# Attention0: the next layer's normalisation statistics split per tile and spread through the tile loop

A Trainium2 kernel in raw Bass, reviewed for correctness before it was run.

## The reference

~~~python
import numpy as np
import jax
import jax.numpy as jnp
def _softmax(x, axis=-1):
    return jax.nn.softmax(x, axis=axis)
def _gelu(x):
    return jax.nn.gelu(x, approximate=True)
def _silu(x):
    return jax.nn.silu(x)
def _sigmoid(x):
    return jax.nn.sigmoid(x)
def _layernorm(x, axis=-1, eps=1e-05):
    m = jnp.mean(x, axis=axis, keepdims=True)
    v = jnp.var(x, axis=axis, keepdims=True)
    return (x - m) / jnp.sqrt(v + eps)
def _scatter_add(tgt, idx, src, axis=0):
    return tgt.at[idx].add(src)
def _segment_sum(src, seg, n):
    return jax.ops.segment_sum(src, seg, n)
kernel_name = 'mk_macaron_d2_jaxref_r8_b19262'
def setup_inputs(seed: int=0):
    np.random.seed(seed)
    _w = jnp.asarray
    def _L0_attn_setup():
        import jax, jax.numpy as jnp
        import numpy as np
        H = 256
        Q_RANK = 32
        SCALE = float(np.sqrt(Q_RANK))
        key = jax.random.key(seed)
        k_x, k_s, k_a, k_o, k_b = jax.random.split(key, 5)
        B, L = (4, 512)
        x = jax.random.normal(k_x, (B, L, H), dtype=jnp.float32)
        Ws = jax.random.normal(k_s, (H, Q_RANK), dtype=jnp.float32) / np.sqrt(H)
        Wa = jax.random.normal(k_a, (H, Q_RANK), dtype=jnp.float32) / np.sqrt(H)
        Wo = jax.random.normal(k_o, (H, H), dtype=jnp.float32) / np.sqrt(H)
        bo = jax.random.normal(k_b, (H,), dtype=jnp.float32) * 0.01
        return {'x': x, 'Ws': Ws, 'Wa': Wa, 'Wo': Wo, 'bo': bo}
    _L0_attn_in = _L0_attn_setup()
    def _L0_ffn_setup():
        import jax, jax.numpy as jnp
        import numpy as np
        B, S, H = (1, 256, 256)
        E, K, I = (16, 4, 176)
        IS = 352
        CAP = 128
        key = jax.random.key(seed)
        ks = jax.random.split(key, 8)
        sc = 0.02
        return {'hidden_states': jax.random.normal(ks[0], (B, S, H), jnp.float32), 'gate_w': jax.random.normal(ks[1], (E, H), jnp.float32) * sc, 'w_gate': jax.random.normal(ks[2], (E, H, I), jnp.float32) * sc, 'w_up': jax.random.normal(ks[3], (E, H, I), jnp.float32) * sc, 'w_down': jax.random.normal(ks[4], (E, I, H), jnp.float32) * sc, 'sw_gate': jax.random.normal(ks[5], (H, IS), jnp.float32) * sc, 'sw_up': jax.random.normal(ks[6], (H, IS), jnp.float32) * sc, 'sw_down': jax.random.normal(ks[7], (IS, H), jnp.float32) * sc}
    _L0_ffn_in = _L0_ffn_setup()
    def _L1_attn_setup():
        import jax, jax.numpy as jnp
        import numpy as np
        DIM = 256
        NUM_HEADS = 16
        HEAD_DIM = 128
        T_LEN = 256
        W_MAX = 1.0
        def _init_linear(key, out_f, in_f):
            std = 0.5 * in_f ** (-0.5)
            bound = 3.0 ** 0.5 * std
            return jax.random.uniform(key, (out_f, in_f), jnp.float32, -bound, bound)
        def _rope_tables(T, dh, dtype):
            af = (1.0 / 1024.0) ** jnp.linspace(0.0, 1.0, dh // 4, dtype=jnp.float32)
            af = jnp.concatenate([af, jnp.zeros(dh // 4, jnp.float32)])
            theta = jnp.arange(T, dtype=jnp.float32)[:, None] * af[None, :]
            return (jnp.cos(theta), jnp.sin(theta))
        def _apply_rope(x_BTHD, cos, sin):
            x = x_BTHD.astype(jnp.float32)
            x1, x2 = jnp.split(x, 2, axis=-1)
            c = cos[None, :, None, :]
            s = sin[None, :, None, :]
            y1 = x1 * c + x2 * s
            y2 = -x1 * s + x2 * c
            return jnp.concatenate([y1, y2], axis=-1).astype(x_BTHD.dtype)
        key = jax.random.key(seed)
        kx, kq, kk, kv, ko = jax.random.split(key, 5)
        hdim = NUM_HEADS * HEAD_DIM
        return {'x': jax.random.normal(kx, (1, T_LEN, DIM), jnp.float32), 'Wq': _init_linear(kq, hdim, DIM), 'Wk': _init_linear(kk, hdim, DIM), 'Wv': _init_linear(kv, hdim, DIM), 'Wo': _init_linear(ko, DIM, hdim)}
    _L1_attn_in = _L1_attn_setup()
    def _L1_ffn_setup():
        import jax, jax.numpy as jnp
        import numpy as np
        HIDDEN = 256
        INTER = 704
        B, S = (2, 256)
        def _ternary(key, shape):
            return jax.random.randint(key, shape, -1, 2).astype(jnp.float32)
        key = jax.random.key(seed)
        ks = jax.random.split(key, 7)
        x = jax.random.normal(ks[0], (B, S, HIDDEN), dtype=jnp.float32)
        gate_w = _ternary(ks[1], (INTER, HIDDEN))
        up_w = _ternary(ks[2], (INTER, HIDDEN))
        down_w = _ternary(ks[3], (HIDDEN, INTER))
        gate_s = jax.random.uniform(ks[4], (INTER,), minval=0.01, maxval=0.1, dtype=jnp.float32)
        up_s = jax.random.uniform(ks[5], (INTER,), minval=0.01, maxval=0.1, dtype=jnp.float32)
        down_s = jax.random.uniform(ks[6], (HIDDEN,), minval=0.01, maxval=0.1, dtype=jnp.float32)
        return {'x': x, 'gate_w': gate_w, 'up_w': up_w, 'down_w': down_w, 'gate_s': gate_s, 'up_s': up_s, 'down_s': down_s}
    _L1_ffn_in = _L1_ffn_setup()
    _d = {'L0_attn_x': _L0_attn_in['x'], 'L0_attn_Ws': _L0_attn_in['Ws'], 'L0_attn_Wa': _L0_attn_in['Wa'], 'L0_attn_Wo': _L0_attn_in['Wo'], 'L0_attn_bo': _L0_attn_in['bo'], 'L0_ffn_gate_w': _L0_ffn_in['gate_w'], 'L0_ffn_w_gate': _L0_ffn_in['w_gate'], 'L0_ffn_w_up': _L0_ffn_in['w_up'], 'L0_ffn_w_down': _L0_ffn_in['w_down'], 'L0_ffn_sw_gate': _L0_ffn_in['sw_gate'], 'L0_ffn_sw_up': _L0_ffn_in['sw_up'], 'L0_ffn_sw_down': _L0_ffn_in['sw_down'], 'L1_attn_Wq': _L1_attn_in['Wq'], 'L1_attn_Wk': _L1_attn_in['Wk'], 'L1_attn_Wv': _L1_attn_in['Wv'], 'L1_attn_Wo': _L1_attn_in['Wo'], 'L1_ffn_gate_w': _L1_ffn_in['gate_w'], 'L1_ffn_up_w': _L1_ffn_in['up_w'], 'L1_ffn_down_w': _L1_ffn_in['down_w'], 'L1_ffn_gate_s': _L1_ffn_in['gate_s'], 'L1_ffn_up_s': _L1_ffn_in['up_s'], 'L1_ffn_down_s': _L1_ffn_in['down_s']}
    _x0 = _d['L0_attn_x']
    _d['L0_attn_x'] = jax.random.normal(jax.random.fold_in(jax.random.key(seed), 1), (1, 2048, 256), dtype=_x0.dtype)
    del _x0
    return _d
def reference(L0_attn_x, L0_attn_Ws, L0_attn_Wa, L0_attn_Wo, L0_attn_bo, L0_ffn_gate_w, L0_ffn_w_gate, L0_ffn_w_up, L0_ffn_w_down, L0_ffn_sw_gate, L0_ffn_sw_up, L0_ffn_sw_down, L1_attn_Wq, L1_attn_Wk, L1_attn_Wv, L1_attn_Wo, L1_ffn_gate_w, L1_ffn_up_w, L1_ffn_down_w, L1_ffn_gate_s, L1_ffn_up_s, L1_ffn_down_s):
    def _L0_attn_ref(x, Ws, Wa, Wo, bo):
        import jax, jax.numpy as jnp
        import numpy as np
        H = 256
        Q_RANK = 32
        SCALE = float(np.sqrt(Q_RANK))
        B, L, _ = x.shape
        state = jnp.einsum('blh,hr->blr', x, Ws)
        action = jnp.einsum('blh,hr->blr', x, Wa)
        q_values = jnp.einsum('bir,bjr->bij', state, action) / SCALE
        causal = jnp.tril(jnp.ones((L, L), dtype=bool))
        q_values = jnp.where(causal, q_values, -jnp.inf)
        weights = jax.nn.softmax(q_values, axis=-1)
        out = jnp.einsum('bij,bjh->bih', weights, x)
        return jnp.einsum('bih,ho->bio', out, Wo.T) + bo
    def _L0_ffn_ref(hidden_states, gate_w, w_gate, w_up, w_down, sw_gate, sw_up, sw_down):
        import jax, jax.numpy as jnp
        import numpy as np
        B, S, H = (1, 256, 256)
        E, K, I = (16, 4, 176)
        IS = 352
        CAP = 128
        b, s, h = hidden_states.shape
        x = hidden_states.reshape(-1, h)
        T = x.shape[0]
        scores = jax.nn.softmax(x @ gate_w.T, axis=-1)
        topk_w, topk_i = jax.lax.top_k(scores, K)
        topk_w = topk_w / (topk_w.sum(-1, keepdims=True) + 1e-20)
        flat_i = topk_i.reshape(-1)
        flat_w = topk_w.reshape(-1)
        order = jnp.argsort(flat_i)
        se = flat_i[order]
        counts = jax.ops.segment_sum(jnp.ones_like(flat_i), flat_i, num_segments=E)
        starts = jnp.cumsum(counts) - counts
        rank = jnp.arange(T * K) - starts[se]
        tok = order // K
        slot = jnp.where(rank < CAP, rank, CAP)
        buf = jnp.full((E, CAP + 1), T, dtype=jnp.int32).at[se, slot].set(tok)[:, :CAP]
        wbuf = jnp.zeros((E, CAP + 1), x.dtype).at[se, slot].set(flat_w[order])[:, :CAP]
        xpad = jnp.concatenate([x, jnp.zeros((1, h), x.dtype)], axis=0)
        xg = xpad[buf]
        gact = jax.nn.silu(jnp.einsum('ech,ehi->eci', xg, w_gate))
        mid = gact * jnp.einsum('ech,ehi->eci', xg, w_up)
        eout = jnp.einsum('eci,eih->ech', mid, w_down) * wbuf[..., None]
        y = jnp.zeros((T + 1, h), x.dtype).at[buf.reshape(-1)].add(eout.reshape(-1, h))[:T]
        shared = jax.nn.silu(x @ sw_gate) * (x @ sw_up) @ sw_down
        return (y + shared).reshape(b, s, h)
    def _L1_attn_ref(x, Wq, Wk, Wv, Wo):
        import jax, jax.numpy as jnp
        import numpy as np
        DIM = 256
        NUM_HEADS = 16
        HEAD_DIM = 128
        T_LEN = 256
        W_MAX = 1.0
        def _init_linear(key, out_f, in_f):
            std = 0.5 * in_f ** (-0.5)
            bound = 3.0 ** 0.5 * std
            return jax.random.uniform(key, (out_f, in_f), jnp.float32, -bound, bound)
        def _rope_tables(T, dh, dtype):
            af = (1.0 / 1024.0) ** jnp.linspace(0.0, 1.0, dh // 4, dtype=jnp.float32)
            af = jnp.concatenate([af, jnp.zeros(dh // 4, jnp.float32)])
            theta = jnp.arange(T, dtype=jnp.float32)[:, None] * af[None, :]
            return (jnp.cos(theta), jnp.sin(theta))
        def _apply_rope(x_BTHD, cos, sin):
            x = x_BTHD.astype(jnp.float32)
            x1, x2 = jnp.split(x, 2, axis=-1)
            c = cos[None, :, None, :]
            s = sin[None, :, None, :]
            y1 = x1 * c + x2 * s
            y2 = -x1 * s + x2 * c
            return jnp.concatenate([y1, y2], axis=-1).astype(x_BTHD.dtype)
        B, T, _ = x.shape
        H, Dh = (NUM_HEADS, HEAD_DIM)
        scale = Dh ** 0.5 / W_MAX ** 2 / Dh
        q = (x @ Wq.T).reshape(B, T, H, Dh)
        k = (x @ Wk.T).reshape(B, T, H, Dh)
        v = (x @ Wv.T).reshape(B, T, H, Dh)
        cos, sin = _rope_tables(T, Dh, x.dtype)
        q = _apply_rope(q, cos, sin)
        k = _apply_rope(k, cos, sin)
        scores = jnp.einsum('bthd,bshd->bhts', q, k) * scale
        causal = jnp.tril(jnp.ones((T, T), bool))
        scores = jnp.where(causal[None, None], scores, -jnp.inf)
        attn = jax.nn.softmax(scores, axis=-1)
        y = jnp.einsum('bhts,bshd->bthd', attn, v).reshape(B, T, H * Dh)
        return y / 3.0 @ Wo.T
    def _L1_ffn_ref(x, gate_w, up_w, down_w, gate_s, up_s, down_s):
        import jax, jax.numpy as jnp
        import numpy as np
        HIDDEN = 256
        INTER = 704
        B, S = (2, 256)
        def _ternary(key, shape):
            return jax.random.randint(key, shape, -1, 2).astype(jnp.float32)
        b, s, h = x.shape
        xf = x.reshape(b * s, h)
        g = jnp.einsum('th,ih->ti', xf, gate_w) * gate_s
        u = jnp.einsum('th,ih->ti', xf, up_w) * up_s
        hdn = jax.nn.silu(g) * u
        out = jnp.einsum('ti,hi->th', hdn, down_w) * down_s
        return out.reshape(b, s, -1)
    x = L0_attn_x
    x = x + 0.5 * _L0_ffn_ref(_layernorm(x, axis=-1), L0_ffn_gate_w, L0_ffn_w_gate, L0_ffn_w_up, L0_ffn_w_down, L0_ffn_sw_gate, L0_ffn_sw_up, L0_ffn_sw_down)
    x = x + _L0_attn_ref(_layernorm(x, axis=-1), L0_attn_Ws, L0_attn_Wa, L0_attn_Wo, L0_attn_bo)
    x = x + 0.5 * _L0_ffn_ref(_layernorm(x, axis=-1), L0_ffn_gate_w, L0_ffn_w_gate, L0_ffn_w_up, L0_ffn_w_down, L0_ffn_sw_gate, L0_ffn_sw_up, L0_ffn_sw_down)
    x = x + 0.5 * _L1_ffn_ref(_layernorm(x, axis=-1), L1_ffn_gate_w, L1_ffn_up_w, L1_ffn_down_w, L1_ffn_gate_s, L1_ffn_up_s, L1_ffn_down_s)
    x = x + _L1_attn_ref(_layernorm(x, axis=-1), L1_attn_Wq, L1_attn_Wk, L1_attn_Wv, L1_attn_Wo)
    x = x + 0.5 * _L1_ffn_ref(_layernorm(x, axis=-1), L1_ffn_gate_w, L1_ffn_up_w, L1_ffn_down_w, L1_ffn_gate_s, L1_ffn_up_s, L1_ffn_down_s)
    return x
_drawn_inputs = setup_inputs
def setup_inputs(seed=0):
    import zlib
    import numpy as np
    out = dict(_drawn_inputs(seed))
    spreads = {}
    factors = {'L0_attn_bo': 5.252,
     'L0_ffn_gate_w': 8.0,
     'L0_ffn_w_gate': 8.0,
     'L0_ffn_w_up': 8.0,
     'L0_ffn_w_down': 8.0,
     'L1_attn_Wq': 8.0,
     'L1_attn_Wk': 8.0,
     'L1_attn_Wv': 7.71,
     'L1_attn_Wo': 7.697}
    for name, (base, spread) in spreads.items():
        noise = np.random.default_rng([zlib.crc32(name.encode()), seed]).standard_normal(out[name].shape)
        drawn = base * np.exp(spread * noise) if base else spread * noise
        out[name] = jnp.asarray(drawn.astype(out[name].dtype))
    for name, factor in factors.items():
        out[name] = (out[name] * factor).astype(out[name].dtype)
    return out
~~~

## The kernel before

This version passed the check below.

Parts that the change does not touch are left out, as marked.

~~~python
import itertools
from contextlib import ExitStack
import numpy as np
import concourse.bass as bass
from concourse import mybir
from concourse.alu_op_type import AluOpType as ALU
F32 = mybir.dt.float32
F32R = mybir.dt.float32r
BF16 = mybir.dt.bfloat16
I32 = mybir.dt.int32
U32 = mybir.dt.uint32
ACT = mybir.ActivationFunctionType
AX = mybir.AxisListType
P = 128
H = 256
HK = H // P
T = 2048
NT = T // P
CH = 512
NCH = T // CH
BANK = 512
EPS = 1e-5
NE, TOPK, CAP = 16, 4, 128
I0 = 176
I0P = 256
IK = I0P // P
IS = 352
ISM = 3
R0 = 32
NH, DH = 16, 128
G = NT // 2
I1 = 704
I1M = 6
NEG = -1e30
class Signal:
    def __init__(self, nc, stack, name, step=1):
        self.sem, self.step = stack.enter_context(nc.semaphore(name)), step
        self.total, self.after = 0, {}
        self.one = self.sem, step
    def plan(self, keys):
        for key in keys:
            self.total += self.step
            self.after[key] = self.total
    def __getitem__(self, key):
        return self.sem, self.after[key]
def as_f32(ap):
    return ap.bitcast(F32)
class Core:
    def __init__(self, nc, stack, src):
        self.nc, self.stack, self.src, self.rooms_made, self.flags = nc, stack, src, 0, {}
        sb = lambda name, shape, dt: stack.enter_context(nc.sbuf_tensor("sb_" + name, shape, dt))
# ... lines 52 to 58 left out
        self.xn_rows = nc.dram_tensor("xn_rows", (T + CAP, H + NE), F32).ap()
        self.y_rows = [nc.dram_tensor(f"y_rows{b}", (T + CAP, H), F32).ap() for b in range(2)]
    def late_rooms(self, stack):
        sb = lambda name, shape, dt=F32: stack.enter_context(self.nc.sbuf_tensor("late_" + name, shape, dt))
# ... lines 63 to 65 left out
    def flag(self, name, step=1):
        if name not in self.flags:
            self.flags[name] = Signal(self.nc, self.stack, name, step)
        assert self.flags[name].step == step
        return self.flags[name]
    def loads(self, name):
# ... lines 72 to 76 left out
    def rooms(self, stack):
        self.rooms_made += 1
        tag = f"phase{self.rooms_made}_"
        return (lambda name, shape, dt=F32: stack.enter_context(self.nc.sbuf_tensor(tag + name, shape, dt)),
                lambda name, shape, dt=F32: stack.enter_context(self.nc.psum_tensor(tag + name, shape, dt)))
def run(core, stage):
    with core.nc.Block() as block:
# ... lines 84 to 87 left out
        block.sync(stage.sp)
def products(pe, out, left_hi, left_lo, rights, first=True, last=True):
    n = len(rights)
    for c, (r_hi, r_lo) in enumerate(rights):
        pe.matmul(out, left_hi[c], r_hi, start=first and c == 0, stop=False)
        pe.matmul(out, left_hi[c], r_lo, start=False, stop=False)
        done = pe.matmul(out, left_lo[c], r_hi, start=False, stop=last and c == n - 1)
    return done
class ChunkNorm:
    def __init__(self, core, sb, tag, chunks, banks=None, xn=None, add_y=False, keep_rows=False, first=False, after=None, by_act={}, quick=(), groups=None, like=None):
        self.core, self.tag, self.chunks, self.banks = core, tag, tuple(chunks), banks
        self.by_act = {c: by_act.get(c, 2) for c in self.chunks}
        flag = lambda what: core.flag(("ln_" if like is None else "ln_next_") + what)
        self.add_y, self.keep_rows, self.first, self.after, self.quick = add_y, keep_rows, first, after, quick
        self.groups = {chunks[0]: chunks for chunks in groups or [(c,) for c in self.chunks]}
        self.group = {c: g for g, chunks in self.groups.items() for c in chunks}
        if like is None:
            self.xn = sb("ln_xn", [P, NT, H])[:] if xn is None else xn
            self.stats, self.mv = sb("ln_stats", [P, NT, 6]), sb("ln_mv", [P, NT, 2])
            self.var, self.rstd, self.tmp, self.shift = (sb(f"ln_{n}", [P, NT]) for n in ("var", "rstd", "tmp", "shift"))
        else:
            self.xn, self.stats, self.mv = like.xn if xn is None else xn, like.stats, like.mv
            self.var, self.rstd, self.tmp, self.shift = like.var, like.rstd, like.tmp, like.shift
        self.room = self.xn.shape[1]
        self.x_in = [core.loads(f"{'y' if add_y else 'x'}_in{c}") for c in range(NCH)]
        for c in self.chunks:
            if first:
                self.x_in[c].plan([tag])
        keys = [(tag, c) for c in self.chunks]
        self.measured, self.powered, self.step, self.exact = flag("measured"), flag("powered"), flag("step"), core.flag("ln_exact")
        self.normed_v, self.normed_a = flag("normed_v"), flag("normed_a")
        self.measured.plan([(*key, n) for key in keys for n in range(2)])
        self.step.plan([(tag, g, n) for g in self.groups for n in range(2 if g in quick else 7)])
        self.exact.plan([(tag, g, n) for g in self.groups if g in quick for n in (2, 3, 5)])
        self.powered.plan([(tag, g) for g in self.groups])
        self.normed_v.plan([key for key in keys if self.by_act[key[1]] < 4])
        self.normed_a.plan([key for key in keys if self.by_act[key[1]]])
        self.turned, self.hi, self.lo = flag("turned"), flag("hi"), flag("lo")
        for s in (self.turned, self.hi, self.lo):
            s.plan([(*key, k) for key in keys for k in range(HK)])
        self.rows_out = core.loads("xn_out")
        if keep_rows:
            self.rows_out.plan(keys)
    def wait_rows(self, engine, c):
        if self.by_act[c] < 4:
            engine.wait_ge(*self.normed_v[self.tag, c])
        if self.by_act[c]:
            engine.wait_ge(*self.normed_a[self.tag, c])
    def sp_store(self, sp):
        rows = self.core.xn_rows[0:T, 0:H].rearrange("(t p) h -> p t h", p=P)
        for c in self.chunks:
            self.wait_rows(sp, c)
            if c - 1 in self.chunks:
                sp.wait_ge(*self.rows_out[self.tag, c - 1])
            sp.dma_start(rows[:, 4 * c:4 * c + 4, :], self.xn[:, 4 * c % self.room:4 * c % self.room + 4, :]).then_inc(*self.rows_out.one)
    def dve_stats(self, dve, c):
        key, tiles = (self.tag, c), range(4 * c, 4 * c + 4)
        if self.first or self.add_y:
            dve.wait_ge(*self.x_in[c][self.tag])
        if self.after:
            dve.wait_ge(*self.after(c))
        for t in tiles:
            done = dve.bn_stats(self.stats[:, t, :], self.core.x[:, t, :])
        done.then_inc(*self.measured.one)
        dve.wait_ge(*self.measured[(*key, 0)])
        for t in tiles:
            done = dve.bn_aggr(self.mv[:, t, :], self.stats[:, t, :])
        done.then_inc(*self.measured.one)
    def tiles(self, g):
        return slice(4 * self.groups[g][0], 4 * self.groups[g][-1] + 4)
    def pool_inverse(self, pool, c):
        tag, tiles = self.tag, self.tiles(c)
        var, rstd, tmp, shift = (a[:, tiles] for a in (self.var, self.rstd, self.tmp, self.shift))
        pool.wait_ge(*self.measured[tag, self.groups[c][-1], 1])
        pool.tensor_scalar(var, self.mv[:, tiles, 1], EPS, None, ALU.add).then_inc(*self.step.one)
        pool.wait_ge(*self.step[tag, c, 0])
        pool.tensor_tensor(rstd, var, self.core.half[:, 0:tiles.stop - tiles.start], ALU.pow).then_inc(*self.step.one)
        if c in self.quick:
            return
        pool.wait_ge(*self.step[tag, c, 1])
        pool.tensor_tensor(tmp, rstd, rstd, ALU.mult).then_inc(*self.step.one)
        pool.wait_ge(*self.step[tag, c, 2])
        pool.tensor_tensor(tmp, tmp, var, ALU.mult).then_inc(*self.step.one)
        pool.wait_ge(*self.step[tag, c, 3])
        pool.tensor_scalar(tmp, tmp, -0.5, 1.5, ALU.mult, ALU.add).then_inc(*self.step.one)
        pool.wait_ge(*self.step[tag, c, 4])
        pool.tensor_tensor(rstd, rstd, tmp, ALU.mult).then_inc(*self.step.one)
        pool.wait_ge(*self.step[tag, c, 5])
        pool.tensor_tensor(tmp, self.mv[:, tiles, 0], rstd, ALU.mult).then_inc(*self.step.one)
        pool.wait_ge(*self.step[tag, c, 6])
        pool.tensor_scalar(shift, tmp, -1.0, None, ALU.mult).then_inc(*self.powered.one)
    def dve_inverse(self, dve, c):
        tag, tiles = self.tag, self.tiles(c)
        var, rstd, tmp = (a[:, tiles] for a in (self.var, self.rstd, self.tmp))
        dve.wait_ge(*self.step[tag, c, 1])
        dve.tensor_tensor(tmp, rstd, rstd, ALU.mult).then_inc(*self.exact.one)
# ... lines 184 to 187 left out
        dve.wait_ge(*self.exact[tag, c, 5])
        dve.scalar_tensor_tensor(self.shift[:, tiles], self.mv[:, tiles, 0], -1.0, rstd, ALU.mult, ALU.mult).then_inc(*self.powered.one)
    def wait_room(self, engine, c):
        if (old := c - self.room // 4) in self.chunks:
# ... lines 192 to 228 left out
class Start:
    def __init__(self, core):
        self.core = core
        self.x_in = [core.loads(f"x_in{c}") for c in range(NCH)]
        self.constants = core.loads("constants_in")
        self.constants.plan(["ident", "ident_b", "mask_b"])
    def sp_x(self, sp, chunks):
        core = self.core
        rows = core.src["x"].rearrange("(t p) h -> p t h", p=P)
        for c in chunks:
            sp.dma_start(core.x[:, 4 * c:4 * c + 4, :], rows[:, 4 * c:4 * c + 4, :]).then_inc(*self.x_in[c].one)
    def sp_constants(self, sp):
        core, src = self.core, self.core.src
# ... lines 242 to 245 left out
class Kept:
    def __init__(self, core, stack):
        sb = lambda name, shape, dt=F32: stack.enter_context(core.nc.sbuf_tensor("kept_" + name, shape, dt))
# ... lines 249 to 253 left out
        self.row_id, self.base = sb("row_id", [P, 1]), sb("base", [P, 1])
        self.tiles = sb("tiles", [P, NT, NE], BF16)
        self.minor, self.same = sb("minor", [P, NE]), sb("same", [P, P // NE, NE])
class Routed:
    SLOTS, FETCHED = 4, 6
    AMONG, BEHIND = 6, 11
    def __init__(self, core, stack, tag, then, kept, start=None, ahead=()):
# ... lines 261 to 293 left out
        self.out = sb("out", [P, 4, H])
        mine = [c for c in range(NCH) if c not in ahead]
        self.norm = ChunkNorm(core, sb, tag, mine, keep_rows=True, first=start is not None, quick=mine)
        sig = lambda what: core.flag("routed_" + what)
        self.order = self.plan_order()
# ... lines 299 to 362 left out
    def plan_order(self):
        shared = []
        for q in range(NCH * ISM):
            shared.append([("gate", q)] + ([("round", q - 1)] if q else []))
            shared.append([("up", q)] + ([("round", q)] if q == NCH * ISM - 1 else []))
            if q % ISM == 0 and q:
                shared.append([("sums", q // ISM - 1, 0)])
            if q % ISM == (0 if q < NCH * ISM - ISM else ISM - 1) and q >= ISM:
                shared.append([("sums", min(q // ISM, NCH - 1) - 1, 1)])
        shared += [[("sums", NCH - 1, half)] for half in range(2)]
        order = []
        def fill(count):
            for _ in range(min(count, len(shared))):
                order.extend(shared.pop(0))
        fill(2)
        order.append(shared[0].pop(0))
        rest = shared.pop(0)
        fill(1)
        shared[0] += rest
        order += [("rank",), ("mark_rows",)]
        fill(2)
        order.append(("mark_low", 0))
        fill(1)
        order.append(("mark_low", 1))
        fill(1)
        order += [("mark_tiles", 0), ("mark_tiles", 1)]
        fill(2)
        order += [("find", 0), ("find", 1), ("weights",)]
        fill(1)
        order.append(("mask",))
        fill(1)
        order += [("pick",), *(("fetch", n) for n in range(self.FETCHED))]
# ... lines 395 to 790 left out
    def dve_constants(self, dve):
# ... lines 792 to 796 left out
        dve.wait_ge(*self.consts_in[self.tag, 2])
        dve.tensor_scalar(self.kept.tiles[:], self.tile_id[:].unsqueeze(2).broadcast_to([P, NT, NE]), NT + 1.0, float(P), ALU.add, ALU.mult)
        self.link(dve, dve.tensor_scalar(self.kept.base[:], self.kept.row_id[:], float(T + P), None, ALU.add))
    def dve_weigh_tokens(self, dve):
# ... lines 801 to 859 left out
GROWN = ((0, 0), (0, 1), (1, 0), (1, 1), (0, 2), (1, 2), (0, 3), (1, 3))
# ... lines 861 to 866 left out
KEEP = 3
COVER = 29
LAG = 1
class Softmax:
# ... lines 871 to 889 left out
    def lay_out(self, order):
        for step in order:
            if step[0] == "score":
                self.place[step[1:]] = len(self.place)
            if step[0] in self.RING:
                self.ring_use[step] = len(self.users)
                self.users.append(step)
        chunks = list(self.place)
        self.scored.plan(chunks)
        self.peaked.plan(chunks)
        self.old_chunk = {key: chunks[n - 4] if n >= 4 else None for n, key in enumerate(chunks)}
        tiles = [step[1:] for step in order if step[0] == "exp"]
        self.biased.plan(step[1:] for step in order if step[0] == "peak")
        self.p_done.plan((*key, c) for key in tiles for c in self.chunks(key[1]))
        inverted = [step[1:] for step in order if step[0] == "invert"]
        self.summed.plan(key for key in inverted if key[1] >= 4)
        self.inverse.plan(inverted)
        turns = [step[1:] for step in order if step[0] == "turn"]
        for s in (self.turned, self.t_hi, self.t_lo):
            s.plan(turns)
        self.old_tile = {key: tiles[n - 2] if n >= 2 else None for n, key in enumerate(tiles)}
    def bank(self, key):
        return self.place[key] % 4
# ... lines 913 to 956 left out
    def dve_invert(self, dve, key, slot, old_use):
        h, t = key
        inv, n = self.inv[:, slot, t:t + 1], t // 4 + 1
        dve.wait_ge(*self.p_done[h, t, t // 4])
        if old_use is not None:
            dve.wait_ge(*old_use)
        if n > 1:
# ... lines 964 to 972 left out
        bank, place = self.ring_bank(("turn", *key)), self.bank(key)
        pe.wait_ge(*self.p_done[key])
        self.pe_ring_wait(pe, ("turn", *key))
        for j in range(self.blocks(t, b)):
            done = pe.transpose(bank[:, j * P:(j + 1) * P], self.p[:, (4 * place + j) * P:(4 * place + j + 1) * P], self.core.ident[:])
        done.then_inc(*self.turned.one)
    def turn_views(self, key):
        h, t, b = key
        n, buf = self.blocks(t, b), (t // 2) % 2
        where = (slice(None), slice(4 * b, 4 * b + n), slice((t % 2) * P, (t % 2 + 1) * P))
        value = self.ring_bank(("turn", *key))[:, 0:n * P].rearrange("p (a b) -> p a b", b=P)
        return self.pt_hi[buf][where], self.pt_lo[buf][where], value
    def act_turn(self, act, key, old_use):
        hi, lo, value = self.turn_views(key)
        act.wait_ge(*self.turned[key])
        if old_use is not None:
            act.wait_ge(*old_use)
        act.activation(hi, value, ACT.Copy).then_inc(*self.t_hi.one)
    def dve_turn(self, dve, key):
        hi, lo, value = self.turn_views(key)
        dve.wait_ge(*self.t_hi[key])
        dve.tensor_tensor(lo, value, as_f32(hi), ALU.subtract).then_inc(*self.t_lo.one)
class Attention0(Softmax):
    RING = ("flip", "state", "action", "values", "turn", "next_flip")
    NEXT = {12: [("next_stats", 0)], 13: [("next_rows", 0), ("next_stats", 1)], 14: [("next_flip", 0), ("next_rows", 1), ("next_stats", 2)],
            15: [("next_flip", 1), ("next_rows", 2)], 16: [("next_flip", 2)]}
    IDLE = {("flip", 0, 0): 22, ("state", 0): 6, ("score", 0, 0, 0): 9, ("score", 0, 1, 0): 5}
    def __init__(self, core, stack, tag, then, add_y=False):
        super().__init__(core, stack, "attn")
        self.tag = tag
        sb = self.sb
        self.names = ("ws", "wa", "wo0")
        self.w_hi, self.w_lo = ({n: sb(part + n, [P, HK, w], F32R) for n, w in zip(self.names, (P, P, H))} for part in ("hi_", "lo_"))
        self.raw = {n: self.p[:, at:at + HK * w].rearrange("p (k w) -> p k w", k=HK) for n, at, w in zip(self.names, (1024, 1280, 1536), (P, P, H))}
        self.bo = sb("bo", [P, H])
        self.s4, self.a4 = sb("s4", [P, T], F32R), sb("a4", [P, T], F32R)
        self.v_hi, self.v_lo = sb("v_hi", [P, NT, H], F32R), sb("v_lo", [P, NT, H], F32R)
        self.norm = ChunkNorm(core, sb, tag, range(NCH), add_y=add_y, quick=(0,), groups=((0,), (1, 2), (3,)),
                              xn=sb("ln_xn", [P, NT // 2, H])[:])
        self.weights_in = {n: core.loads("attn0_in_" + n) for n in (*self.names, "bo")}
        for s in self.weights_in.values():
            s.plan([tag])
        self.weight_hi, self.weight_lo = core.flag("attn0_w_hi"), core.flag("attn0_w_lo")
        for s in (self.weight_hi, self.weight_lo):
            s.plan(self.names)
        sig = lambda what: core.flag(f"attn_{what}")
        self.added = sig("added")
        self.added.plan(range(NT))
        self.next = ChunkNorm(core, sb, then, range(NCH - 1), after=lambda c: self.added[4 * c + 3], like=self.norm,
                              by_act={c: 4 for c in range(NCH)}, keep_rows=True)
        self.order = self.plan_order()
        self.lay_out(self.order)
        self.projected, self.rounded, self.rest = sig("projected"), sig("rounded"), sig("rest")
        steps = [step for step in self.order if step[0] in ("state", "action")]
        for s in (self.projected, self.rounded, self.rest):
            s.plan(steps)
        self.valued, self.v_hi_done, self.v_lo_done = sig("valued"), sig("v_hi"), sig("v_lo")
        for s in (self.valued, self.v_hi_done, self.v_lo_done):
            s.plan(step[1] for step in self.order if step[0] == "values")
        self.weighed, self.biased_x = sig("pv"), sig("out")
        self.weighed.plan(step[1:] for step in self.order if step[0] == "pv")
        self.biased_x.plan(range(NCH))
    def plan_order(self):
        project = lambda c: [("flip", c, 0), ("flip", c, 1), ("state", c), ("action", c)]
        order = [("stats", 0), ("inverse", 0), ("grow", 5), ("grow", 6), ("rows", 0), *project(0)[:2], ("weights", "ws"),
                 ("weights", "wa"), *project(0)[2:], ("stats", 1), ("weights", "wo0"), ("stats", 2), ("inverse", 1), ("grow", 7),
                 ("score", 0, 0, 0), ("peak", 0, 0), ("exp", 0, 0)]
        for t in range(NT + 1):
            nc = t // 4 + 1
            if nc < NCH and t % 4 == 0:
                order.append(("rows", nc))
            if t == 4:
                order += [("stats", 3), ("inverse", 3)]
            late = [(what, c, *k) for what, c in self.NEXT.get(t, ()) for k in (((0,), (1,)) if what == "next_flip" else ((),))]
            if t < NT:
                order += late
            if nc < NCH and t % 4 == 1:
                order += project(nc)[:2]
            if nc < NCH and t % 4 == 2:
                order += project(nc)[2:]
            if t < NT and t % 2 == 0:
                order.append(("values", t // 2))
            work = [("pv", t - 1, j) for j in range(t)]
            more = t + 1 if t + 1 < NT else None
            lag = LAG if t > 2 else 0
            steps = 0 if t == NT else max(t // 4 + lag, (more or 0) // 4) + 1
            early = max(0, len(work) - COVER // 4)
            for b in range(steps):
                if more and b <= more // 4:
                    order.append(("score", 0, more, b))
                    if b == more // 4:
                        order.append(("peak", 0, more))
                if 0 <= b - lag <= t // 4:
                    order.append(("turn", 0, t, b - lag))
                while work and t - len(work) < early * (b + 1) // steps:
                    order.append(work.pop(0))
            if more:
                order.append(("exp", 0, more))
            if t < NT:
                order.append(("invert", 0, t))
            if t == NT:
                work[8:8] = late
            order += work
        return order
    def ring_read(self, step):
        if step[0] == "turn":
            return self.t_lo[step[1:]]
        if step[0] == "flip":
            return self.norm.lo[(self.tag, *step[1:])]
        if step[0] == "next_flip":
            return self.next.lo[(self.next.tag, *step[1:])]
        return self.v_lo_done[step[1]] if step[0] == "values" else self.rest[step]
    def old_pt(self, t, b):
        return self.weighed[t - 4, min(4 * b + 3, t - 4)] if t >= 4 and 4 * b <= t - 4 else None
    def scale(self, name):
        return float(R0) ** -0.5 if name == "ws" else 1.0
    def projection(self, what):
        return ("ws", self.s4, ((64, 128),)) if what == "state" else ("wa", self.a4, ((32, 64), (96, 128)))
    def sp(self, sp):
        for name in self.names:
            sp.dma_start(self.raw[name], self.core.src[name]).then_inc(*self.weights_in[name].one)
        sp.dma_start(self.bo[:], self.core.src["bo"].partition_broadcast(P)).then_inc(*self.weights_in["bo"].one)
        self.next.sp_store(sp)
        sp.wait_ge(*self.next.rows_out[self.next.tag, NCH - 2])
    def pool(self, pool):
        for step in self.order:
            if step[0] == "inverse":
                self.norm.pool_inverse(pool, step[1])
            elif step[0] == "next_stats":
                self.next.pool_inverse(pool, step[1])
            elif step[0] == "grow":
                pool_grow(self.core, pool, self.tag, *GROWN[step[1]])
            elif step[0] == "rows":
                c = step[1]
                pool.wait_ge(*self.weights_in["bo"][self.tag])
                x = self.core.x[:, 4 * c:4 * c + 4, :]
                pool.wait_ge(*self.norm.normed_v[self.tag, c])
                pool.wait_ge(*self.norm.normed_a[self.tag, c])
                pool.tensor_tensor(x, x, self.bo[:].unsqueeze(1).broadcast_to([P, 4, H]), ALU.add).then_inc(*self.biased_x.one)
    def pe(self, pe):
        core = self.core
        for step in self.order:
            what = step[0]
            if step in self.IDLE:
                core.keep_warm(pe, self.y[:], self.IDLE[step])
            if what == "flip":
                self.pe_ring_wait(pe, step)
                self.norm.pe_flip(pe, *step[1:], self.ring_bank(step))
            elif what == "next_flip":
                self.pe_ring_wait(pe, step)
                self.next.pe_flip(pe, *step[1:], self.ring_bank(step))
            elif what in ("state", "action"):
                pe.wait_ge(*self.norm.lo[self.tag, step[1], HK - 1])
# ... lines 1126 to 1149 left out
            elif what == "pv":
# ... lines 1151 to 1156 left out
                products(pe, self.y[:, 0:H], [self.pt_hi[buf][:, j, cols]], [self.pt_lo[buf][:, j, cols]],
                         [(self.v_hi[:, j, :], self.v_lo[:, j, :])], first=j == 0, last=j == t).then_inc(*self.weighed.one)
    def act(self, act):
        for step in self.order:
# ... lines 1161 to 1167 left out
            elif what == "flip":
                self.norm.act_flip(act, *step[1:], self.ring_bank(step))
            elif what == "next_rows":
                self.next.act_rows(act, step[1])
            elif what == "next_flip":
                self.next.act_flip(act, *step[1:], self.ring_bank(step))
            elif what in ("state", "action"):
                act.wait_ge(*self.projected[step])
                act.activation(self.projection(what)[1][:, step[1] * CH:(step[1] + 1) * CH], self.ring_bank(step),
                               ACT.Copy).then_inc(*self.rounded.one)
            elif what == "values":
                g = step[1]
                act.wait_ge(*self.valued[g])
                act.activation(self.v_hi[:, 2 * g:2 * g + 2, :], self.ring_bank(step).rearrange("p (a b) -> p a b", a=2),
                               ACT.Copy).then_inc(*self.v_hi_done.one)
            elif what == "exp":
                self.act_exp(act, step[1:])
            elif what == "turn":
                self.act_turn(act, step[1:], self.old_pt(*step[2:]))
    def dve(self, dve):
        core, tag = self.core, self.tag
        for step in self.order:
            what = step[0]
            if what == "stats":
                self.norm.dve_stats(dve, step[1])
            elif what == "weights":
                name = step[1]
                dve.wait_ge(*self.weight_hi[name])
                dve.scalar_tensor_tensor(self.w_lo[name][:], self.raw[name], self.scale(name), as_f32(self.w_hi[name][:]),
                                         ALU.mult, ALU.subtract).then_inc(*self.weight_lo.one)
            elif what == "rows":
                self.norm.dve_rows(dve, step[1])
            elif what == "flip":
                self.norm.dve_rest(dve, *step[1:], self.ring_bank(step))
            elif what == "next_stats":
                self.next.dve_stats(dve, step[1])
            elif what == "next_flip":
                self.next.dve_rest(dve, *step[1:], self.ring_bank(step))
            elif what in ("state", "action"):
                name, out, low = self.projection(what)
                bank, where = self.ring_bank(step), slice(step[1] * CH, (step[1] + 1) * CH)
                dve.wait_ge(*self.rounded[step])
                for a, b in low:
                    done = dve.tensor_tensor(out[a:b, where], bank[a:b, :], as_f32(out[a:b, where]), ALU.subtract)
                done.then_inc(*self.rest.one)
            elif what == "values":
                g = step[1]
                dve.wait_ge(*self.v_hi_done[g])
                dve.tensor_tensor(self.v_lo[:, 2 * g:2 * g + 2, :], self.ring_bank(step).rearrange("p (a b) -> p a b", a=2),
                                  as_f32(self.v_hi[:, 2 * g:2 * g + 2, :]), ALU.subtract).then_inc(*self.v_lo_done.one)
            elif what == "score":
                self.dve_peak_of_chunk(dve, step[1:])
            elif what == "peak":
                self.dve_peak(dve, step[1:])
            elif what == "invert":
                self.dve_invert(dve, step[1:], 0, None)
            elif what == "turn":
                self.dve_turn(dve, step[1:])
            elif what == "pv" and step[1] == step[2]:
                t, x = step[1], core.x[:, step[1], :]
# ... lines 1228 to 1231 left out
class Gated:
    NORM = {(0, 2): [("scale", 0, 1)], (0, 3): [("turn", 0, 1)], (1, 0): [("scale", 0, 2)], (1, 2): [("turn", 0, 2)],
            (1, 3): [("scale", 0, 3)], (1, 5): [("turn", 0, 3)]}
    LATE = {(0, 2): [("measure", 0, 2)], (0, 3): [("invert", 0, 2)], (1, 1): [("measure", 0, 3), ("invert", 0, 3)]}
    NEXT = {(1, 3): [("measure", 1, 0), ("invert", 1, 0)], (2, 0): [("scale", 1, 0)], (2, 1): [("turn", 1, 0)],
            (2, 3): [("measure", 1, 1), ("invert", 1, 1)], (3, 0): [("scale", 1, 1)], (3, 1): [("turn", 1, 1)],
            (3, 3): [("measure", 1, 2)], (NCH, 0): [("invert", 1, 2), ("scale", 1, 2), ("turn", 1, 2)]}
    PAIRS = I1 // P
    N_UP = (2 * PAIRS + 1) * P
    def __init__(self, core, stack, tag, add_y=False, result=None, then=None, ahead=()):
        self.core, self.tag, self.result, self.add_y, self.ahead = core, tag, result, add_y, ahead
        sb, psum = core.rooms(stack)
        self.up_ps, self.turn_ps, self.down_ps = (psum(n, [P, banks, BANK]) for n, banks in (("up_ps", 4), ("turn_ps", 2), ("down_ps", 2)))
# ... lines 1245 to 1271 left out
        for s in (self.down, self.scaled, self.added):
            s.plan([(tag, c, j) for c in range(NCH) for j in range(4)])
        late = {c: 4 for c in range(NCH)}
        self.norm = ChunkNorm(core, sb, tag, [c for c in range(NCH) if c not in ahead], add_y=add_y, by_act={**late, 0: 2}, quick=(0,))
        self.norms = [self.norm]
        if then:
            self.norms.append(ChunkNorm(core, sb, then, range(NCH - 1), after=lambda c: self.added[tag, c, 3], like=self.norm, by_act=late))
            self.next_in = {n: core.loads(f"attn1_in_{n}") for n in ("qk", "wv")}
            self.next_scaled, self.next_hi = core.flag("attn_qk_scaled"), {n: core.flag(f"attn_{n}_hi") for n in ("qk", "wv")}
            for s in (*self.next_in.values(), self.next_scaled, *self.next_hi.values()):
                s.plan([then])
        self.then = then
        work = [self.LATE, self.NORM] + [self.NEXT] * bool(then)
        self.behind = {(c, m): [step for table in work for step in table.get((c, m), []) if step[2] in self.norms[step[1]].chunks]
                       for c, m in (*itertools.product(range(NCH), range(I1M)), (NCH, 0))}
        self.flips = [(0, c) for c in self.norm.chunks[:1] if c == 0] + [(n, c) for steps in self.behind.values() for what, n, c in steps if what == "turn"]
        self.stored = core.loads("stored")
        if result is not None:
            self.stored.plan((c, j) for c in range(NCH) for j in range(4))
    def before(self, c, m):
# ... lines 1292 to 1297 left out
    def down_after(self, c):
        return I1M - 1 if c == NCH - 1 and not self.then else 1
    def down_bank(self, j):
        return self.down_ps[:, j % 2, 0:H]
    def sp(self, sp):
# ... lines 1303 to 1310 left out
        if self.then:
            sp.dma_start(core.raw_qk[:], src["qk"][0]).then_inc(*self.next_in["qk"].one)
            sp.dma_start(core.raw_wv[:], src["wv"][0]).then_inc(*self.next_in["wv"].one)
            sp.dma_start(core.rope[:], src["rope"]).then_inc(*core.loads("rope_in").one)
        if self.result is not None:
            rows = self.result.rearrange("(t p) h -> t p h", p=P)
            for c in range(NCH):
# ... lines 1318 to 1350 left out
    def pe_up(self, pe, c, m):
# ... lines 1352 to 1363 left out
        done.then_inc(*self.up.one)
    def pe_down(self, pe, c, tiles=range(4)):
        tag = self.tag
        if c == 0:
            pe.wait_ge(*self.down_w_lo[tag, I1M - 1])
            pe.wait_ge(*self.padded[tag, 1])
        for j in tiles:
            if j >= 2 or c:
                pe.wait_ge(*self.added[(tag, c, j - 2) if j >= 2 else (tag, c - 1, j + 2)])
            cols = slice(j * P, (j + 1) * P)
            for m in range(I1M):
                if j == 0:
                    pe.wait_ge(*self.lo[tag, c, m])
                done = products(pe, self.down_bank(j), [self.h_hi[:, c % 2, m, cols]], [self.h_lo[:, c % 2, m, cols]],
                                [(self.dn_hi[:, m, :], self.dn_lo[:, m, :])], first=m == 0, last=m == I1M - 1)
            done.then_inc(*self.down.one)
    def raw(self, m):
# ... lines 1381 to 1389 left out
    def act(self, act):
        tag = self.tag
        if 0 not in self.ahead:
            self.norm.act_rows(act, 0)
        self.act_up_weights(act, 0)
        if 0 not in self.ahead:
            self.act_turn(act, 0, 0)
        for m in range(1, 2 if self.ahead else 4):
# ... lines 1398 to 1400 left out
        for c in range(NCH):
            for m in range(I1M):
# ... lines 1403 to 1408 left out
                if c == 0 and m == 0:
                    for late in range(4, I1M):
                        self.act_up_weights(act, late)
                if c == 0:
                    act.wait_ge(*self.down_in[tag])
# ... lines 1414 to 1487 left out
    def dve_piece(self, dve, c, m):
# ... lines 1489 to 1493 left out
        dve.scalar_tensor_tensor(self.mul[rows, m % 2, :], u, self.us[slice(64, P) if half else rows, m:m + 1],
                                 self.gate[rows, m % 2, :], ALU.mult, ALU.mult).then_inc(*self.acted.one)
    def dve_add(self, dve, c, tiles=range(4)):
        for j in tiles:
            row, key = self.core.x[:, 4 * c + j, :], (self.tag, c, j)
# ... lines 1499 to 1542 left out
PLAN = (
# ... lines 1544 to 1560 left out
AHEAD = (0, 1)
LAST = {7: "n", 8: "n", 9: "n", 10: "n", 12: "n", 13: "n", 14: "n", 15: "n"}
FIRST = {0: "fipSvTxsssssss", 1: "sSxFvvossiTf", 2: "STsxFFpvssssis"}
class Attention1(Softmax):
    RING = ("project", "values", "turn", "out", "flip", "next_flip")
# ... lines 1566 to 1707 left out
    def pe(self, pe):
        core = self.core
        for step in self.order:
# ... lines 1711 to 1755 left out
            elif what == "pv":
# ... lines 1757 to 1765 left out
                products(pe, self.y[:, q], [self.v_hi[:, j, v]], [self.v_lo[:, j, v]],
                         [(self.pt_hi[buf][:, j, q], self.pt_lo[buf][:, j, q])], first=j == 0, last=j == 2 * g + 1).then_inc(*self.weighed.one)
            elif what == "out":
                h, g = key
# ... lines 1770 to 1981 left out
def _layouts(i):
# ... lines 1983 to 1991 left out
    out["ws"], out["wa"] = (_wide(np.tile(a[n], (1, P // R0))) for n in ("L0_attn_Ws", "L0_attn_Wa"))
# ... lines 1993 to 2011 left out
def kernel(**inputs):
# ... lines 2013 to 2016 left out
    src = {n: nc.dram_tensor(n, a.shape, mybir.dt.from_np(a.dtype), kind="ExternalInput").ap() for n, a in arrays.items()}
    out = nc.dram_tensor("out", (T, H), F32, kind="ExternalOutput").ap()
# ... lines 2019 to 2022 left out
~~~

## The change

The change lets the LayerNorm that feeds the phase after Attention0 start earlier. `dve_stats` is split into `dve_stat` (one `bn_stats` per tile) and `dve_vary` (the four `bn_aggr` of a chunk). `Attention0.NEXT` places these small steps, the row normalisation and the transposes from t = 9 on. `plan_order` drops at most one such step after each score/turn group, so that VectorE, ScalarE and TensorE meet short pieces between softmax steps instead of one block at the head of an iteration.

~~~diff
--- before.py
+++ after.py
@@ -140,18 +140,24 @@
             if c - 1 in self.chunks:
                 sp.wait_ge(*self.rows_out[self.tag, c - 1])
             sp.dma_start(rows[:, 4 * c:4 * c + 4, :], self.xn[:, 4 * c % self.room:4 * c % self.room + 4, :]).then_inc(*self.rows_out.one)
     def dve_stats(self, dve, c):
-        key, tiles = (self.tag, c), range(4 * c, 4 * c + 4)
-        if self.first or self.add_y:
-            dve.wait_ge(*self.x_in[c][self.tag])
-        if self.after:
-            dve.wait_ge(*self.after(c))
-        for t in tiles:
-            done = dve.bn_stats(self.stats[:, t, :], self.core.x[:, t, :])
-        done.then_inc(*self.measured.one)
-        dve.wait_ge(*self.measured[(*key, 0)])
-        for t in tiles:
+        for t in range(4 * c, 4 * c + 4):
+            self.dve_stat(dve, t)
+        self.dve_vary(dve, c)
+    def dve_stat(self, dve, t):
+        c = t // 4
+        if t % 4 == 0:
+            if self.first or self.add_y:
+                dve.wait_ge(*self.x_in[c][self.tag])
+            if self.after:
+                dve.wait_ge(*self.after(c))
+        done = dve.bn_stats(self.stats[:, t, :], self.core.x[:, t, :])
+        if t % 4 == 3:
+            done.then_inc(*self.measured.one)
+    def dve_vary(self, dve, c):
+        dve.wait_ge(*self.measured[self.tag, c, 0])
+        for t in range(4 * c, 4 * c + 4):
             done = dve.bn_aggr(self.mv[:, t, :], self.stats[:, t, :])
         done.then_inc(*self.measured.one)
     def tiles(self, g):
         return slice(4 * self.groups[g][0], 4 * self.groups[g][-1] + 4)
@@ -993,10 +999,13 @@
         dve.wait_ge(*self.t_hi[key])
         dve.tensor_tensor(lo, value, as_f32(hi), ALU.subtract).then_inc(*self.t_lo.one)
 class Attention0(Softmax):
     RING = ("flip", "state", "action", "values", "turn", "next_flip")
-    NEXT = {12: [("next_stats", 0)], 13: [("next_rows", 0), ("next_stats", 1)], 14: [("next_flip", 0), ("next_rows", 1), ("next_stats", 2)],
-            15: [("next_flip", 1), ("next_rows", 2)], 16: [("next_flip", 2)]}
+    NEXT = {9: [("next_stat", t) for t in range(4)], 10: [("next_vary", 0), ("next_stat", 4), ("next_stat", 5)],
+            11: [("next_stat", 6), ("next_stat", 7), ("next_vary", 1), ("next_rows", 0)],
+            12: [("next_flip", 0, 0), ("next_flip", 0, 1), ("next_rows", 1)],
+            13: [("next_stat", 8), ("next_flip", 1, 0), ("next_stat", 9), ("next_flip", 1, 1)],
+            14: [("next_stat", 10), ("next_stat", 11), ("next_vary", 2)], 15: [("next_rows", 2)], 16: [("next_flip", 2, 0), ("next_flip", 2, 1)]}
     IDLE = {("flip", 0, 0): 22, ("state", 0): 6, ("score", 0, 0, 0): 9, ("score", 0, 1, 0): 5}
     def __init__(self, core, stack, tag, then, add_y=False):
         super().__init__(core, stack, "attn")
         self.tag = tag
@@ -1042,11 +1051,9 @@
             if nc < NCH and t % 4 == 0:
                 order.append(("rows", nc))
             if t == 4:
                 order += [("stats", 3), ("inverse", 3)]
-            late = [(what, c, *k) for what, c in self.NEXT.get(t, ()) for k in (((0,), (1,)) if what == "next_flip" else ((),))]
-            if t < NT:
-                order += late
+            late = list(self.NEXT.get(t, ()))
             if nc < NCH and t % 4 == 1:
                 order += project(nc)[:2]
             if nc < NCH and t % 4 == 2:
                 order += project(nc)[2:]
@@ -1065,14 +1072,18 @@
                 if 0 <= b - lag <= t // 4:
                     order.append(("turn", 0, t, b - lag))
                 while work and t - len(work) < early * (b + 1) // steps:
                     order.append(work.pop(0))
+                if late:
+                    order.append(late.pop(0))
             if more:
                 order.append(("exp", 0, more))
             if t < NT:
                 order.append(("invert", 0, t))
             if t == NT:
                 work[8:8] = late
+            else:
+                assert not late
             order += work
         return order
     def ring_read(self, step):
         if step[0] == "turn":
@@ -1097,9 +1108,9 @@
     def pool(self, pool):
         for step in self.order:
             if step[0] == "inverse":
                 self.norm.pool_inverse(pool, step[1])
-            elif step[0] == "next_stats":
+            elif step[0] == "next_vary":
                 self.next.pool_inverse(pool, step[1])
             elif step[0] == "grow":
                 pool_grow(self.core, pool, self.tag, *GROWN[step[1]])
             elif step[0] == "rows":
@@ -1198,10 +1209,12 @@
             elif what == "rows":
                 self.norm.dve_rows(dve, step[1])
             elif what == "flip":
                 self.norm.dve_rest(dve, *step[1:], self.ring_bank(step))
-            elif what == "next_stats":
-                self.next.dve_stats(dve, step[1])
+            elif what == "next_stat":
+                self.next.dve_stat(dve, step[1])
+            elif what == "next_vary":
+                self.next.dve_vary(dve, step[1])
             elif what == "next_flip":
                 self.next.dve_rest(dve, *step[1:], self.ring_bank(step))
             elif what in ("state", "action"):
                 name, out, low = self.projection(what)
~~~

## The check

The check is the build for the chip, then a run in the instruction-level simulator with its race detector on. The run must end, and the outputs must be finite and agree with the reference within bounds. The ways it can end:

A. it passes
B. a data race: two accesses to the same memory (SBUF, PSUM or DRAM) that nothing orders, a PSUM bank conflict among them
C. a semaphore race: a wait that different increments can meet, or an increment or clear that is not ordered with a wait and can change what the wait sees
D. deadlock or hang: instructions wait on each other for ever, whether the build finds the cycle, the simulator stops, or the run times out
E. NaN or inf turns up in an output or on the way
F. wrong values: finite, but they differ from the reference by more than the check allows
G. a read of memory that was never written or still holds another tile's data, or an access out of bounds
H. the build refuses the kernel: no space, an operand or instruction that the hardware rules do not allow, or a check of the builder such as low-precision accumulation
I. the chip stops the program with an error

## The review, before the run

**Does every late step get placed?** One step is popped per pass of `for b in range(steps)`, with `steps = max(t // 4 + lag, (more or 0) // 4) + 1`. That gives 4, 4, 4, 5, 5, 5, 5 for t = 9 to 15. `NEXT` holds 4, 3, 4, 3, 4, 3, 1 steps there, so `assert not late` holds. At t = 16 `steps` is 0, and both flips go in through `work[8:8] = late`.

**x before its statistics.** `dve_stat` waits `self.after(c)` only at `t % 4 == 0`, but the value is `added[4 * c + 3]`, which covers the whole chunk. `("pv", t-1, t-1)` is emitted by the end of iteration t. So `added[3]`, `added[7]` and `added[11]` come in iterations 4, 8 and 12. Stats 0, 4 and 8 come in iterations 9, 10 and 13. VectorE therefore never waits for an add placed later in its own stream.

**`measured` counts.** The plan is (0,0), (0,1), (1,0), (1,1), (2,0), (2,1). The issue order is stat 3, vary 0, stat 7, vary 1, stat 11, vary 2, so the increments match one for one. `dve_vary` still waits for `measured[..., 0]` before `bn_aggr` reads `stats`. The Trainium skill's page "VectorE: DVE Perf Modes" says that the DRAIN does not make a same-engine read after write safe, and names the semaphore among the cures. Other callers of `dve_stats` get the old instruction sequence.

**Pool.** `pool_inverse` moved to `next_vary`, after the second increment it waits for. It runs chunks 0, 1, 2 in plan order, with seven `step` increments and one `powered` each.

**Shared statistics buffers.** `next` shares `stats`, `mv`, `var`, `rstd`, `tmp` and `shift` with `norm`, but touches tiles 0 to 11 only. The last `norm` rows on those tiles are chunk 2 at t = 4. Rows 3 at t = 8 uses tiles 12 to 15. Those reads reach VectorE through the flips, projections and values before t = 9.

**xn ring, the place deserving least trust.** It has room for 8 tiles. `wait_room` looks only inside its own chunks, so next chunks 0 and 1 have no explicit wait on `norm`.
- Next rows 0 (t = 11) reuses slots 0–3 from norm chunk 2, flipped at t = 5.
- Next rows 1 (t = 12) reuses slots 4–7 from norm chunk 3, flipped at t = 9.
- `by_act` is 4, so ScalarE does all the writing. ScalarE handled those norm flips earlier in its own stream, after PE had transposed them.
- Next rows 2 (t = 15) reuses chunk 0's slots. Its flip is at t = 12 and the SP store is issued in chunk order. `wait_room` is unchanged and applies here because chunk 0 is in `next.chunks`.

**Transposed operands.** Next flips of chunks 0 and 1 move to t = 12 and 13, while values 7 at t = 14 still reads norm chunk 3. A two-chunk buffer would be overwritten, but the following phase takes three chunks ahead, so the destination must hold distinct chunks. Values for chunks 0, 1 and 2 end at t = 2, 6 and 10. ScalarE waits `valued[g]` for each, and VectorE waits `v_hi_done[g]`.

**PSUM ring.** `lay_out` numbers users from the new order, and `ring_read` knows `next_flip` with its two indices. PE's wait names an earlier user. VectorE's remainder waits for ScalarE's copy, so the two do not read the bank together. Score banks depend on score order, which is unchanged.

**Deadlock.** All compute engines walk the same `order`. Chunk 0 goes stats 9, vary 10, rows 11, flips 12. Chunk 1 goes stats 10–11, vary 11, rows 12, flips 13. Chunk 2 goes stats 13–14, vary 14, rows 15, flips 16. Every dependency points back in that list. SP stores chunks 0, 1, 2 as their rows appear.

**Shapes and numerics.** The instructions, operands and dtypes are unchanged, with no new allocation or semaphore. No arithmetic is reassociated. The visible pool and dve code handle the new step names, and no visible code still expects `next_stats`.

Chances: A 92%, B 3%, C 1%, D 2%, E 0.3%, F 1%, G 0.3%, H 0.3%, I 0.1%.
Forecast: A

## The result

The version passed the check. It also gave the right result on a Trainium2 chip.

## Which parts matter

Each of these was run through the same check:

- the change without its part at lines 1046 to 1048 (from `late = [(what, c, *k) for what, c in self.NEXT.get(t, ()) for k in (((`) of the kernel before: was refused by the build ("ValueError: too many values to unpack (expected 2) /   line 2034, in kernel: program(nc, src, out) /   line 1964, in program: run(core, Attention0(core, inner, "attention0", "routed1", add_y=True))")

## Why

**What the run decides.** The version passed the check and gave the right result on a Trainium2 chip. The reasons below come from the code. The one partial run tests only the shape of the step tuples.

**Placement of the late steps.** `steps` is 4, 4, 4, 5, 5, 5, 5 for t = 9 to 15. `NEXT` supplies 4, 3, 4, 3, 4, 3, 1 entries, and one is popped per pass, so `assert not late` holds. The fits at t = 9 and t = 11 are exact: a fifth entry in either would stop the build at that assertion (not run). At t = 16 `steps` is 0 and `work[8:8] = late` places the last two flips.

**The tuple shape.** The new `NEXT` holds three-part entries such as `("next_flip", 0, 0)`. With the old comprehension `for what, c in self.NEXT.get(t, ())` kept, the build refused the kernel: "too many values to unpack (expected 2)". By the table, t = 12 is the first trip with such an entry. The table and its reader had to change together.

**Statistics after the residual add.** `dve_stat` waits `added[4 * c + 3]` only at the first tile of a chunk, but that value covers all four tiles. The adds for tiles 3, 7 and 11 sit in trips 4, 8 and 12, because `("pv", t - 1, j)` is emitted in trip t. The first statistics sit in trips 9, 10 and 13. VectorE does both, so tile 8 placed ahead of `("pv", 11, 11)` would make VectorE wait for its own later add and hang (not run).

**Counts on `measured`.** The plan is (0,0), (0,1), (1,0), (1,1), (2,0), (2,1). The issue order is stat 3, vary 0, stat 7, vary 1, stat 11, vary 2. If stat 7 came before vary 0, its increment would satisfy the wait in `pool_inverse` for (0,1), and Pool could read `mv` before `bn_aggr` wrote it (not run).

**The eight-tile `xn` ring.** The printed test in `wait_room` looks only at chunks of its own norm, so it gives next chunks 0 and 1 no wait against the old norm. Order comes from ScalarE's stream. `act_flip` for old chunks 2 and 3 (trips 5 and 9) must wait for PE's transposes before it can copy them. The next rows, all written by ScalarE since `by_act` is 4, follow in trips 11 and 12. Next rows 1 ahead of the flips of old chunk 3 could overwrite rows PE still has to read (not run). For next chunk 2, the slots were last used by the next norm's own chunk 0; `old` is 0, which is in `self.chunks`, so the branch in `wait_room` is taken.

**Transposed operands.** Next flip 1 now comes in trip 13, ahead of values 7 in trip 14, which still needs old chunk 3. The destination is in lines left out. The earlier order already put next flip 0 ahead of values 7 and passed, so chunk 0 does not share space with chunk 3. For chunk 1, the pass is the evidence.

**Step names.** The printed `pool` loop skips a step whose name it does not test for. Had Pool kept `next_stats`, it would not compute `rstd` and `shift` for the next rows, and no `powered` increment would come (not run).

**Not settled.** No run moved a single step to an unsafe trip, so the margins are counted and not measured. The body of `wait_room`, the PSUM ring wait and the flips are among the lines left out. Nothing shown says whether the change saves time.

## On a chip

The Trainium skill's page "PSUM — Partial Sum Buffer" shows that on silicon an overlap of two engines on one bank and quadrant gives an error and can give wrong data, so an overlap that the race detector missed would matter there. Here a run on a Trainium2 chip also gave the right result, which narrows that doubt for the timing it had. How many chip runs there were is not shown.

## The review in hindsight

The forecast of A was right. The deciding step was counting trips: the sizes of `steps` against `NEXT`, the adds in trips 4, 8 and 12 against statistics in 9, 10 and 13, and the six `measured` increments in plan order. It also found a place where no explicit wait is printed, the `xn` ring across the two norms, and closed it for next chunks 0 and 1 through ScalarE's own stream rather than by trusting `wait_room`.

One step was weaker than it read. "the following phase takes three chunks ahead, so the destination must hold distinct chunks" shows that chunks 0 to 2 differ from each other, not that chunk 3 differs from them. The kernel before gives a better argument: there `order += late` put next flip 0 ahead of values 7 in trip 14, and that version passed. For chunk 1 the destination's size lies in lines left out, so the inference could not be finished by reading.

The review did not discuss that the table's new tuple shape depends on the rewritten `late` line, which the partial run shows.

## What to carry to other kernels

When steps of a shared schedule are moved earlier, count for each one the trip of its producer and the trip of the last reader of the buffer it overwrites, engine by engine. A trip count gives only the order of issue within one engine's stream; between engines, and also within one engine where the earlier instruction must have finished, as between `bn_stats` and `bn_aggr` on VectorE here, find the semaphore waits that carry the order as well. Where a reuse wait covers only its own object's chunks, look for another chain, such as one engine that had to wait for the old reader before it writes the new data, and add a wait if there is none. When a table's entries change shape, change every reader of the table with it: the partial run shows the build refusing the mixture.
